# Filler GpSimd memsets placed between the indirect row gathers, with a closing wait on their semaphore

A Trainium2 kernel in raw Bass, reviewed for correctness before it was run.

## The reference

~~~python
import numpy as np
import jax
import jax.numpy as jnp
def _softmax(x, axis=-1):
    return jax.nn.softmax(x, axis=axis)
def _gelu(x):
    return jax.nn.gelu(x, approximate=True)
def _silu(x):
    return jax.nn.silu(x)
def _sigmoid(x):
    return jax.nn.sigmoid(x)
def _layernorm(x, axis=-1, eps=1e-05):
    m = jnp.mean(x, axis=axis, keepdims=True)
    v = jnp.var(x, axis=axis, keepdims=True)
    return (x - m) / jnp.sqrt(v + eps)
def _scatter_add(tgt, idx, src, axis=0):
    return tgt.at[idx].add(src)
def _segment_sum(src, seg, n):
    return jax.ops.segment_sum(src, seg, n)
kernel_name = 'mk_dlrm_tower_d1_rec_r8_f0e18f'
def setup_inputs(seed: int=0):
    np.random.seed(seed)
    _w = jnp.asarray
    def _rec_inputs():
        import jax
        import jax.numpy as jnp
        _tk = jax.random.key(seed)
        dense_ctx = jax.random.normal(jax.random.fold_in(_tk, 190), (512, 16), jnp.float32)
        ids = jnp.stack([jax.random.randint(jax.random.fold_in(_tk, 200 + f), (512,), 0, v, jnp.int32) for f, v in enumerate([1250, 125000, 125000, 125000, 12500, 125000, 1000, 1250, 125000, 1000, 1000, 125000, 1250, 1250, 1250, 125000, 1000, 1000, 12500, 125000, 125000, 1250, 1250, 12500, 1250, 12500, 1000, 1000, 1000, 1250, 1250, 125000, 1250, 1250, 12500, 12500, 125000, 125000, 1250, 1000, 125000, 12500, 1000, 12500, 1000, 125000, 12500, 1250, 1250, 12500])], axis=1)
        tbl_0 = 0.05 * jax.random.normal(jax.random.fold_in(_tk, 500 + 0), (1250, 16), jnp.float32)
        tbl_1 = 0.05 * jax.random.normal(jax.random.fold_in(_tk, 500 + 1), (125000, 16), jnp.float32)
        tbl_2 = 0.05 * jax.random.normal(jax.random.fold_in(_tk, 500 + 2), (125000, 16), jnp.float32)
        tbl_3 = 0.05 * jax.random.normal(jax.random.fold_in(_tk, 500 + 3), (125000, 16), jnp.float32)
        tbl_4 = 0.05 * jax.random.normal(jax.random.fold_in(_tk, 500 + 4), (12500, 16), jnp.float32)
        tbl_5 = 0.05 * jax.random.normal(jax.random.fold_in(_tk, 500 + 5), (125000, 16), jnp.float32)
        tbl_6 = 0.05 * jax.random.normal(jax.random.fold_in(_tk, 500 + 6), (1000, 16), jnp.float32)
        tbl_7 = 0.05 * jax.random.normal(jax.random.fold_in(_tk, 500 + 7), (1250, 16), jnp.float32)
        tbl_8 = 0.05 * jax.random.normal(jax.random.fold_in(_tk, 500 + 8), (125000, 16), jnp.float32)
        tbl_9 = 0.05 * jax.random.normal(jax.random.fold_in(_tk, 500 + 9), (1000, 16), jnp.float32)
        tbl_10 = 0.05 * jax.random.normal(jax.random.fold_in(_tk, 500 + 10), (1000, 16), jnp.float32)
        tbl_11 = 0.05 * jax.random.normal(jax.random.fold_in(_tk, 500 + 11), (125000, 16), jnp.float32)
        tbl_12 = 0.05 * jax.random.normal(jax.random.fold_in(_tk, 500 + 12), (1250, 16), jnp.float32)
        tbl_13 = 0.05 * jax.random.normal(jax.random.fold_in(_tk, 500 + 13), (1250, 16), jnp.float32)
        tbl_14 = 0.05 * jax.random.normal(jax.random.fold_in(_tk, 500 + 14), (1250, 16), jnp.float32)
        tbl_15 = 0.05 * jax.random.normal(jax.random.fold_in(_tk, 500 + 15), (125000, 16), jnp.float32)
        tbl_16 = 0.05 * jax.random.normal(jax.random.fold_in(_tk, 500 + 16), (1000, 16), jnp.float32)
        tbl_17 = 0.05 * jax.random.normal(jax.random.fold_in(_tk, 500 + 17), (1000, 16), jnp.float32)
        tbl_18 = 0.05 * jax.random.normal(jax.random.fold_in(_tk, 500 + 18), (12500, 16), jnp.float32)
        tbl_19 = 0.05 * jax.random.normal(jax.random.fold_in(_tk, 500 + 19), (125000, 16), jnp.float32)
        tbl_20 = 0.05 * jax.random.normal(jax.random.fold_in(_tk, 500 + 20), (125000, 16), jnp.float32)
        tbl_21 = 0.05 * jax.random.normal(jax.random.fold_in(_tk, 500 + 21), (1250, 16), jnp.float32)
        tbl_22 = 0.05 * jax.random.normal(jax.random.fold_in(_tk, 500 + 22), (1250, 16), jnp.float32)
        tbl_23 = 0.05 * jax.random.normal(jax.random.fold_in(_tk, 500 + 23), (12500, 16), jnp.float32)
        tbl_24 = 0.05 * jax.random.normal(jax.random.fold_in(_tk, 500 + 24), (1250, 16), jnp.float32)
        tbl_25 = 0.05 * jax.random.normal(jax.random.fold_in(_tk, 500 + 25), (12500, 16), jnp.float32)
        tbl_26 = 0.05 * jax.random.normal(jax.random.fold_in(_tk, 500 + 26), (1000, 16), jnp.float32)
        tbl_27 = 0.05 * jax.random.normal(jax.random.fold_in(_tk, 500 + 27), (1000, 16), jnp.float32)
        tbl_28 = 0.05 * jax.random.normal(jax.random.fold_in(_tk, 500 + 28), (1000, 16), jnp.float32)
        tbl_29 = 0.05 * jax.random.normal(jax.random.fold_in(_tk, 500 + 29), (1250, 16), jnp.float32)
        tbl_30 = 0.05 * jax.random.normal(jax.random.fold_in(_tk, 500 + 30), (1250, 16), jnp.float32)
        tbl_31 = 0.05 * jax.random.normal(jax.random.fold_in(_tk, 500 + 31), (125000, 16), jnp.float32)
        tbl_32 = 0.05 * jax.random.normal(jax.random.fold_in(_tk, 500 + 32), (1250, 16), jnp.float32)
        tbl_33 = 0.05 * jax.random.normal(jax.random.fold_in(_tk, 500 + 33), (1250, 16), jnp.float32)
        tbl_34 = 0.05 * jax.random.normal(jax.random.fold_in(_tk, 500 + 34), (12500, 16), jnp.float32)
        tbl_35 = 0.05 * jax.random.normal(jax.random.fold_in(_tk, 500 + 35), (12500, 16), jnp.float32)
        tbl_36 = 0.05 * jax.random.normal(jax.random.fold_in(_tk, 500 + 36), (125000, 16), jnp.float32)
        tbl_37 = 0.05 * jax.random.normal(jax.random.fold_in(_tk, 500 + 37), (125000, 16), jnp.float32)
        tbl_38 = 0.05 * jax.random.normal(jax.random.fold_in(_tk, 500 + 38), (1250, 16), jnp.float32)
        tbl_39 = 0.05 * jax.random.normal(jax.random.fold_in(_tk, 500 + 39), (1000, 16), jnp.float32)
        tbl_40 = 0.05 * jax.random.normal(jax.random.fold_in(_tk, 500 + 40), (125000, 16), jnp.float32)
        tbl_41 = 0.05 * jax.random.normal(jax.random.fold_in(_tk, 500 + 41), (12500, 16), jnp.float32)
        tbl_42 = 0.05 * jax.random.normal(jax.random.fold_in(_tk, 500 + 42), (1000, 16), jnp.float32)
        tbl_43 = 0.05 * jax.random.normal(jax.random.fold_in(_tk, 500 + 43), (12500, 16), jnp.float32)
        tbl_44 = 0.05 * jax.random.normal(jax.random.fold_in(_tk, 500 + 44), (1000, 16), jnp.float32)
        tbl_45 = 0.05 * jax.random.normal(jax.random.fold_in(_tk, 500 + 45), (125000, 16), jnp.float32)
        tbl_46 = 0.05 * jax.random.normal(jax.random.fold_in(_tk, 500 + 46), (12500, 16), jnp.float32)
        tbl_47 = 0.05 * jax.random.normal(jax.random.fold_in(_tk, 500 + 47), (1250, 16), jnp.float32)
        tbl_48 = 0.05 * jax.random.normal(jax.random.fold_in(_tk, 500 + 48), (1250, 16), jnp.float32)
        tbl_49 = 0.05 * jax.random.normal(jax.random.fold_in(_tk, 500 + 49), (12500, 16), jnp.float32)
        _rk = jax.random.fold_in(_tk, 7)
        W_top1 = 0.0283866 * jax.random.normal(jax.random.fold_in(_tk, 801), (1241, 512), jnp.float32)
        W_top2 = 0.0441942 * jax.random.normal(jax.random.fold_in(_tk, 802), (512, 256), jnp.float32)
        W_top3 = 0.0625 * jax.random.normal(jax.random.fold_in(_tk, 803), (256, 1), jnp.float32)
        b_top1 = jnp.zeros((512,), jnp.float32)
        b_top2 = jnp.zeros((256,), jnp.float32)
        return (dense_ctx, ids, tbl_0, tbl_1, tbl_2, tbl_3, tbl_4, tbl_5, tbl_6, tbl_7, tbl_8, tbl_9, tbl_10, tbl_11, tbl_12, tbl_13, tbl_14, tbl_15, tbl_16, tbl_17, tbl_18, tbl_19, tbl_20, tbl_21, tbl_22, tbl_23, tbl_24, tbl_25, tbl_26, tbl_27, tbl_28, tbl_29, tbl_30, tbl_31, tbl_32, tbl_33, tbl_34, tbl_35, tbl_36, tbl_37, tbl_38, tbl_39, tbl_40, tbl_41, tbl_42, tbl_43, tbl_44, tbl_45, tbl_46, tbl_47, tbl_48, tbl_49, W_top1, b_top1, W_top2, b_top2, W_top3)
    dense_ctx, ids, tbl_0, tbl_1, tbl_2, tbl_3, tbl_4, tbl_5, tbl_6, tbl_7, tbl_8, tbl_9, tbl_10, tbl_11, tbl_12, tbl_13, tbl_14, tbl_15, tbl_16, tbl_17, tbl_18, tbl_19, tbl_20, tbl_21, tbl_22, tbl_23, tbl_24, tbl_25, tbl_26, tbl_27, tbl_28, tbl_29, tbl_30, tbl_31, tbl_32, tbl_33, tbl_34, tbl_35, tbl_36, tbl_37, tbl_38, tbl_39, tbl_40, tbl_41, tbl_42, tbl_43, tbl_44, tbl_45, tbl_46, tbl_47, tbl_48, tbl_49, W_top1, b_top1, W_top2, b_top2, W_top3 = _rec_inputs()
    def _L0_rec_setup():
        import jax, jax.numpy as jnp
        import numpy as np
        _NUM_FIELDS = 50
        _I_IDX, _J_IDX = np.triu_indices(_NUM_FIELDS, k=1)
        key = jax.random.key(seed)
        x = jax.random.normal(key, (2048, _NUM_FIELDS, 16), dtype=jnp.float32)
        return {'x': x}
    _L0_rec_all = _L0_rec_setup()
    _L0_rec_in = {k: v for k, v in _L0_rec_all.items() if k in ()}
    del _L0_rec_all
    return {'dense_ctx': dense_ctx, 'ids': ids, 'tbl_0': tbl_0, 'tbl_1': tbl_1, 'tbl_2': tbl_2, 'tbl_3': tbl_3, 'tbl_4': tbl_4, 'tbl_5': tbl_5, 'tbl_6': tbl_6, 'tbl_7': tbl_7, 'tbl_8': tbl_8, 'tbl_9': tbl_9, 'tbl_10': tbl_10, 'tbl_11': tbl_11, 'tbl_12': tbl_12, 'tbl_13': tbl_13, 'tbl_14': tbl_14, 'tbl_15': tbl_15, 'tbl_16': tbl_16, 'tbl_17': tbl_17, 'tbl_18': tbl_18, 'tbl_19': tbl_19, 'tbl_20': tbl_20, 'tbl_21': tbl_21, 'tbl_22': tbl_22, 'tbl_23': tbl_23, 'tbl_24': tbl_24, 'tbl_25': tbl_25, 'tbl_26': tbl_26, 'tbl_27': tbl_27, 'tbl_28': tbl_28, 'tbl_29': tbl_29, 'tbl_30': tbl_30, 'tbl_31': tbl_31, 'tbl_32': tbl_32, 'tbl_33': tbl_33, 'tbl_34': tbl_34, 'tbl_35': tbl_35, 'tbl_36': tbl_36, 'tbl_37': tbl_37, 'tbl_38': tbl_38, 'tbl_39': tbl_39, 'tbl_40': tbl_40, 'tbl_41': tbl_41, 'tbl_42': tbl_42, 'tbl_43': tbl_43, 'tbl_44': tbl_44, 'tbl_45': tbl_45, 'tbl_46': tbl_46, 'tbl_47': tbl_47, 'tbl_48': tbl_48, 'tbl_49': tbl_49, 'W_top1': W_top1, 'b_top1': b_top1, 'W_top2': W_top2, 'b_top2': b_top2, 'W_top3': W_top3}
def reference(dense_ctx, ids, tbl_0, tbl_1, tbl_2, tbl_3, tbl_4, tbl_5, tbl_6, tbl_7, tbl_8, tbl_9, tbl_10, tbl_11, tbl_12, tbl_13, tbl_14, tbl_15, tbl_16, tbl_17, tbl_18, tbl_19, tbl_20, tbl_21, tbl_22, tbl_23, tbl_24, tbl_25, tbl_26, tbl_27, tbl_28, tbl_29, tbl_30, tbl_31, tbl_32, tbl_33, tbl_34, tbl_35, tbl_36, tbl_37, tbl_38, tbl_39, tbl_40, tbl_41, tbl_42, tbl_43, tbl_44, tbl_45, tbl_46, tbl_47, tbl_48, tbl_49, W_top1, b_top1, W_top2, b_top2, W_top3):
    import jax
    import jax.numpy as jnp
    def _L0_rec_ref(x):
        import jax, jax.numpy as jnp
        import numpy as np
        _NUM_FIELDS = 50
        _I_IDX, _J_IDX = np.triu_indices(_NUM_FIELDS, k=1)
        gram = jnp.einsum('bid,bjd->bij', x, x)
        return gram[:, _I_IDX, _J_IDX]
    e = jnp.stack([tbl_0[ids[:, 0]], tbl_1[ids[:, 1]], tbl_2[ids[:, 2]], tbl_3[ids[:, 3]], tbl_4[ids[:, 4]], tbl_5[ids[:, 5]], tbl_6[ids[:, 6]], tbl_7[ids[:, 7]], tbl_8[ids[:, 8]], tbl_9[ids[:, 9]], tbl_10[ids[:, 10]], tbl_11[ids[:, 11]], tbl_12[ids[:, 12]], tbl_13[ids[:, 13]], tbl_14[ids[:, 14]], tbl_15[ids[:, 15]], tbl_16[ids[:, 16]], tbl_17[ids[:, 17]], tbl_18[ids[:, 18]], tbl_19[ids[:, 19]], tbl_20[ids[:, 20]], tbl_21[ids[:, 21]], tbl_22[ids[:, 22]], tbl_23[ids[:, 23]], tbl_24[ids[:, 24]], tbl_25[ids[:, 25]], tbl_26[ids[:, 26]], tbl_27[ids[:, 27]], tbl_28[ids[:, 28]], tbl_29[ids[:, 29]], tbl_30[ids[:, 30]], tbl_31[ids[:, 31]], tbl_32[ids[:, 32]], tbl_33[ids[:, 33]], tbl_34[ids[:, 34]], tbl_35[ids[:, 35]], tbl_36[ids[:, 36]], tbl_37[ids[:, 37]], tbl_38[ids[:, 38]], tbl_39[ids[:, 39]], tbl_40[ids[:, 40]], tbl_41[ids[:, 41]], tbl_42[ids[:, 42]], tbl_43[ids[:, 43]], tbl_44[ids[:, 44]], tbl_45[ids[:, 45]], tbl_46[ids[:, 46]], tbl_47[ids[:, 47]], tbl_48[ids[:, 48]], tbl_49[ids[:, 49]]], axis=1)
    z = _L0_rec_ref(e)
    z = z.reshape(z.shape[0], -1)
    h = jnp.concatenate([z, dense_ctx], axis=1)
    h = jnp.maximum(h @ W_top1 + b_top1, 0.0)
    h = jnp.maximum(h @ W_top2 + b_top2, 0.0)
    y = h @ W_top3
    return y
_drawn_inputs = setup_inputs
def setup_inputs(seed=0):
    import zlib
    import numpy as np
    out = dict(_drawn_inputs(seed))
    spreads = {'b_top1': (0.0, 0.1), 'b_top2': (0.0, 0.1)}
    factors = {'tbl_0': 5.47,
     'tbl_1': 4.897,
     'tbl_2': 4.37,
     'tbl_3': 4.44,
     'tbl_4': 4.58,
     'tbl_5': 4.837,
     'tbl_6': 4.315,
     'tbl_7': 4.59,
     'tbl_8': 4.895,
     'tbl_9': 4.638,
     'tbl_10': 4.604,
     'tbl_11': 4.541,
     'tbl_12': 4.307,
     'tbl_13': 4.873,
     'tbl_14': 4.717,
     'tbl_15': 4.489,
     'tbl_16': 4.89,
     'tbl_17': 4.095,
     'tbl_18': 4.721,
     'tbl_19': 5.069,
     'tbl_20': 4.494,
     'tbl_21': 4.711,
     'tbl_22': 4.774,
     'tbl_23': 5.031,
     'tbl_24': 4.527,
     'tbl_25': 4.565,
     'tbl_26': 4.634,
     'tbl_27': 5.207,
     'tbl_28': 4.58,
     'tbl_29': 4.836,
     'tbl_30': 4.932,
     'tbl_31': 5.642,
     'tbl_32': 5.038,
     'tbl_33': 4.625,
     'tbl_34': 5.383,
     'tbl_35': 4.492,
     'tbl_36': 4.617,
     'tbl_37': 4.506,
     'tbl_38': 4.659,
     'tbl_39': 4.278,
     'tbl_40': 4.789,
     'tbl_41': 5.145,
     'tbl_42': 4.726,
     'tbl_43': 4.671,
     'tbl_44': 4.854,
     'tbl_45': 4.564,
     'tbl_46': 4.642,
     'tbl_47': 4.179,
     'tbl_48': 4.746,
     'tbl_49': 4.822}
    for name, (base, spread) in spreads.items():
        noise = np.random.default_rng([zlib.crc32(name.encode()), seed]).standard_normal(out[name].shape)
        drawn = base * np.exp(spread * noise) if base else spread * noise
        out[name] = jnp.asarray(drawn.astype(out[name].dtype))
    for name, factor in factors.items():
        out[name] = (out[name] * factor).astype(out[name].dtype)
    return out
~~~

## The kernel before

This version passed the check below.

~~~python
import itertools
from contextlib import ExitStack
import numpy as np
import concourse.bass as bass
from concourse import mybir
P = 128
B = 512
TILES = B // P
F = 50
D = 16
W = 2 * D
ROWS = [1250, 125000, 125000, 125000, 12500, 125000, 1000, 1250, 125000, 1000, 1000, 125000, 1250,
        1250, 1250, 125000, 1000, 1000, 12500, 125000, 125000, 1250, 1250, 12500, 1250, 12500, 1000,
        1000, 1000, 1250, 1250, 125000, 1250, 1250, 12500, 12500, 125000, 125000, 1250, 1000, 125000,
        12500, 1000, 12500, 1000, 125000, 12500, 1250, 1250, 12500]
R = 10
SMALL = [f for f in range(F) if ROWS[f] <= R * P]
LARGE = [f for f in range(F) if ROWS[f] > R * P]
SLOTS = SMALL + LARGE
NS = len(SMALL)
NL = len(LARGE)
H1 = 512
H2 = 256
Q = 4
QP = P // Q
SIDE = 64
HJ = QP // 2
J = HJ // 2
CH = 12
GC = CH + 1
XS = 1
YS = XS + CH
MS = YS + CH
HALF = NL // 2
UPPER = NS - 1
MID = UPPER + NS
LATE = MID + CH
COLS = LATE + CH - 1
WIDE = SIDE - 1
XB = COLS - WIDE
TAIL = 4
CUT = YS - TAIL
SC = 3
WC = 3 * SC
NWC = -(-NS // WC)
NSC = -(-NS // SC)
ROUND = 1.5 * 2 ** 23
TABLE_PARTS = [(0, SC), (SC, 3 * SC), (3 * SC, 6 * SC), (6 * SC, NS)]
def field_groups(size):
    return [(a, min(a + size, NS)) for a in range(0, NS, size)]
def build_tower(nc, quotients, ids, ids_t, extra, small, w1, w2, b2, w3, iota_in, out, *tables):
    f32 = mybir.dt.float32
    bf16 = mybir.dt.bfloat16
    i32 = mybir.dt.int32
    ALU = mybir.AluOpType
    ACT = mybir.ActivationFunctionType
    AX = mybir.AxisListType
    ctx = ExitStack()
    with ctx:
        def sb(name, shape, dt=f32):
            return ctx.enter_context(nc.sbuf_tensor(name, shape, dt))
        def ps(name, shape):
            return ctx.enter_context(nc.psum_tensor(name, shape, f32))
        def sem(name):
            return ctx.enter_context(nc.semaphore(name))
        ids_sb = sb("ids_sb", [P, TILES, F], i32)
        ids_t_sb = sb("ids_t_sb", [NS, B], i32)
        iota = sb("iota", [P, 3 + R])
        table = sb("table", [P, NS, R * D])
        w1_sb = sb("w1_sb", [P, CH, H1])
        w2_sb = sb("w2_sb", [P, H1 // P, H2])
        b2_sb = sb("b2_sb", [1, H2])
        w3_sb = sb("w3_sb", [P, H2])
        zero = sb("zero", [P, 1])
        quot_f = sb("quot_f", [NS, B])
        quot_t = sb("quot_t", [P, B], bf16)
        wide = sb("wide", [P, 2, NS * P], bf16)
        quot = sb("quot", [P, TILES, NS])
        rem = sb("rem", [P, TILES, NS])
        mask = sb("mask", [P, TILES, NS, R])
        onehot = sb("onehot", [P, 2, NS, P])
        picked = sb("picked", [P, 3, SC, D, R])
        fixed = sb("fixed", [P, 2, 2 * NS - 1, W])
        moving = sb("moving", [P, TILES, MS, W])
        scols = sb("scols", [P, 2, QP, COLS])
        mcols = sb("mcols", [P, 2, QP, MS])
        blocks = sb("blocks", [P, 2, QP, MS, Q])
        z = sb("z", [P, TILES, CH, P])
        ones = sb("ones", [1, P])
        h1t = sb("h1t", [P, H1 // P, P])
        h2w = sb("h2w", [P, H2])
        y = sb("y", [P, TILES])
        gram = ps("gram", [P, Q, 512])
        p1 = ps("p1", [P, H1])
        pt = ps("pt", [P, 2 * H2])
        psm = ps("psm", [P, 2, 512])
        ids_loaded = sem("ids_loaded")
        ids_t_loaded = sem("ids_t_loaded")
        consts_loaded = sem("consts_loaded")
        tables_loaded = [sem(f"tables_loaded{n}") for n in range(len(TABLE_PARTS))]
        w1_loaded = sem("w1_loaded")
        w2_loaded = sem("w2_loaded")
        extra_loaded = sem("extra_loaded")
        cleared = sem("cleared")
        tail_gathered = sem("tail_gathered")
        mid_gathered = [sem(f"mid_gathered{t}") for t in range(TILES)]
        late_gathered = [sem(f"late_gathered{t}") for t in range(TILES)]
        quot_stored = sem("quot_stored")
        wide_loaded = [sem(f"wide_loaded{t}") for t in range(TILES)]
        quot_ready = sem("quot_ready")
        ones_ready = sem("ones_ready")
        zero_ready = sem("zero_ready")
        wide_ready = sem("wide_ready")
        rows_made = sem("rows_made")
        rows_used = sem("rows_used")
        folded = sem("folded")
        padded = sem("padded")
        smalls_placed = sem("smalls_placed")
        small_cols = sem("small_cols")
        mid_cols = sem("mid_cols")
        late_cols = sem("late_cols")
        mid_upper = sem("mid_upper")
        late_upper = sem("late_upper")
        zeroed = sem("zeroed")
        mid_blocks = [sem(f"mid_blocks{n}") for n in range(2)]
        late_blocks = [sem(f"late_blocks{n}") for n in range(2)]
        y_made = sem("y_made")
        x_made = sem("x_made")
        y_copied = [sem(f"y_copied{n}") for n in range(2)]
        x_copied = [sem(f"x_copied{n}") for n in range(2)]
        pair_copied = [sem(f"pair_copied{n}") for n in range(2)]
        sums_made = sem("sums_made")
        h1t_ready = sem("h1t_ready")
        tail_sums = [sem(f"tail_sums{k}") for k in range(H1 // P)]
        tail_ready = [sem(f"tail_ready{k}") for k in range(H1 // P)]
        p2_made = sem("p2_made")
        y_ready = sem("y_ready")
        stored = sem("stored")
        dve_step = sem("dve_step")
        block = ctx.enter_context(nc.Block())
        top_mask = iota[:, 2 + R:3 + R]
        def gram_out(bank, cols, j, a, b):
            g = gram[SIDE * (j // HJ):SIDE * (j // HJ) + cols, bank + j % HJ // J, 0:QP * GC]
            return g.rearrange("p (c q j) -> p c q j", c=GC, q=Q)[:, a:b, :, j % J]
        def diagonal(copy, t, q, a, b):
            return copy(blocks[QP * q:QP * (q + 1), t % 2, :, a:b, q], mcols[QP * q:QP * (q + 1), t % 2, :, a:b])
        def unload(copy, t, half, h, bank, a, b, chunk):
            g = gram[SIDE * half:SIDE * half + WIDE, bank:bank + 2, 0:QP * GC].rearrange("p n (c j) -> p c n j", c=GC)
            to = z[SIDE * h:SIDE * h + WIDE, t, chunk:chunk + (b - a) // 2, SIDE * half:SIDE * (half + 1)]
            return copy(to.rearrange("p k (n j) -> p k n j", n=2),
                        g[:, 1 + a:1 + b].rearrange("p (k h) n j -> p k h n j", h=2)[:, :, h])
        def unload_pair(copy, t, half):
            return copy(z[SIDE:SIDE + 1, t, 0, SIDE * half:SIDE * (half + 1)].rearrange("p (n j) -> p n j", n=2),
                        gram[SIDE * half:SIDE * half + 1, 0:2, 0:QP])
        def hidden_sums(t, k):
            if t < TILES - 1:
                return p1[:, P * k:P * (k + 1)]
            return (psm[:, 0, 0:P], psm[:, 1, 0:P], p1[:, 0:P], gram[:, 2, 0:P])[k]
        @block.sync
        def _(sp):
            sp.dma_start(ids_sb[:], ids).then_inc(ids_loaded, 16)
            sp.dma_start(ids_t_sb[:], ids_t).then_inc(ids_t_loaded, 16)
            sp.dma_start(iota[:], iota_in).then_inc(consts_loaded, 16)
            def load_table(n):
                a, b = TABLE_PARTS[n]
                sp.dma_start(table[:, a:b, :], small.rearrange("p (s c) -> p s c", s=NS)[:, a:b, :]
                             ).then_inc(tables_loaded[n], 16)
            def load_wide(t):
                if t >= 2:
                    sp.wait_ge(wide_ready, NWC * (t - 1))
                sp.dma_start(wide[:, t % 2, :], quotients[t:t + 1].to_broadcast([P, NS * P])
                             ).then_inc(wide_loaded[t], 16)
            load_table(0)
            sp.wait_ge(quot_ready, 1)
            sp.dma_start(quotients.rearrange("t (s b) -> s t b", s=NS),
                         quot_t[0:NS, :].rearrange("s (t b) -> s t b", t=TILES)).then_inc(quot_stored, 16)
            sp.wait_ge(quot_stored, 16)
            load_wide(0)
            for n in range(1, len(TABLE_PARTS)):
                load_table(n)
            load_wide(1)
            sp.dma_start(w1_sb[:], w1.rearrange("p (c n) -> p c n", c=CH)).then_inc(w1_loaded, 16)
            for side in range(2):
                sp.dma_start(z[SIDE * side + WIDE:SIDE * (side + 1)], extra[side:side + 1]).then_inc(extra_loaded, 16)
            sp.dma_start(w2_sb[:], w2.rearrange("(k p) n -> p k n", p=P)).then_inc(w2_loaded, 16)
            sp.dma_start(b2_sb[:], b2).then_inc(w2_loaded, 16)
            sp.dma_start(w3_sb[:], w3.to_broadcast([P, H2])).then_inc(w2_loaded, 16)
            load_wide(2)
            load_wide(3)
            sp.wait_ge(y_ready, TILES)
            sp.dma_start(out.rearrange("(p t) o -> p (t o)", t=TILES), y[:]).then_inc(stored, 16)
            sp.wait_ge(stored, 16)
        @block.gpsimd
        def _(pool):
            pool.wait_ge(ids_loaded, 16)
            for t in range(TILES):
                for n in range(HALF):
                    nc.gpsimd.indirect_dma_start(
                        moving[:, t, YS + n, 0:D], None, tables[n],
                        bass.IndirectOffsetOnAxis(ap=ids_sb[:, t, NS + n:NS + n + 1], axis=0),
                    ).then_inc(mid_gathered[t], 16)
                for n in range(HALF):
                    nc.gpsimd.indirect_dma_start(
                        moving[:, t, XS + n, 0:D], None, tables[HALF + n],
                        bass.IndirectOffsetOnAxis(ap=ids_sb[:, t, NS + HALF + n:NS + HALF + n + 1], axis=0),
                    ).then_inc(tail_gathered if t == TILES - 1 and XS + n >= CUT else late_gathered[t], 16)
        @block.scalar
        def _(act):
            act.wait_ge(zero_ready, 1)
            nc.scalar.copy(fixed[:, :, UPPER:, D:], zero[:].unsqueeze(2).unsqueeze(3).to_broadcast(
                [P, 2, NS, D])).then_inc(padded, 1)
            nc.scalar.copy(fixed[:, :, 0:UPPER, 0:D], zero[:].unsqueeze(2).unsqueeze(3).to_broadcast(
                [P, 2, UPPER, D])).then_inc(padded, 1)
            nc.scalar.copy(moving[:, :, 0, 0:D], zero[:].unsqueeze(2).to_broadcast([P, TILES, D])).then_inc(padded, 1)
            for n in range(2):
                nc.scalar.copy(blocks[:, n], zero[:].unsqueeze(2).unsqueeze(3).to_broadcast(
                    [P, QP, MS, Q])).then_inc(zeroed, 1)
            def place_smalls(t):
                act.wait_ge(folded, NSC * (t + 1))
                act.wait_ge(padded, 3)
                nc.scalar.copy(moving[:, t, YS:, D:], fixed[:, t % 2, UPPER:UPPER + CH, 0:D]).then_inc(smalls_placed, 1)
                nc.scalar.copy(moving[:, t, 0:YS, D:], fixed[:, t % 2, UPPER + CH + 1:, 0:D]).then_inc(smalls_placed, 1)
                if t >= 2:
                    act.wait_ge(small_cols, t - 1)
                nc.scalar.copy(fixed[:, t % 2, 0:UPPER, D:], fixed[:, t % 2, UPPER + 1:, 0:D]).then_inc(smalls_placed, 1)
            def raise_mid(t):
                act.wait_ge(mid_cols, t + 1)
                if t >= 2:
                    act.wait_ge(y_made, 2 * (t - 1))
                    act.wait_ge(x_made, 2 * (t - 1))
                act.wait_ge(zeroed, min(t, 1) + 1)
                for q in range(2):
                    diagonal(nc.scalar.copy, t, q, YS, MS).then_inc(mid_blocks[0], 1)
                nc.scalar.activation(scols[:, t % 2, :, MID:LATE], mcols[:, t % 2, :, YS:], ACT.Copy,
                                     scale=top_mask).then_inc(mid_upper, 1)
            def raise_late(t, a, b):
                n = t + (2 if a else 1)
                act.wait_ge(late_cols, n)
                for q in range(2):
                    diagonal(nc.scalar.copy, t, q, a, b).then_inc(late_blocks[0], 1)
                first, last = max(a, XS), min(b, YS - 1)
                if a:
                    act.wait_ge(x_made, 2 * n - 2)
                nc.scalar.activation(scols[:, t % 2, :, LATE + first - XS:LATE + last - XS],
                                     mcols[:, t % 2, :, first:last], ACT.Copy, scale=top_mask).then_inc(late_upper, 1)
            def unload_y(t):
                act.wait_ge(y_made, 2 * (t + 1))
                for h in range(2):
                    unload(nc.scalar.copy, t, 0, h, 2, 0, CH, 0).then_inc(y_copied[0], 1)
            def unload_x(t, a, b):
                act.wait_ge(x_made, 2 * (t + (2 if a else 1)))
                for h in range(2):
                    unload(nc.scalar.copy, t, 0, h, 0, a, b, (CH + a) // 2).then_inc(x_copied[0], 1)
                if not a:
                    act.wait_ge(y_copied[0], 2 * (t + 1))
                    unload_pair(nc.scalar.copy, t, 0).then_inc(pair_copied[0], 1)
            def hidden(t):
                act.wait_ge(sums_made, t + 1)
                if t >= 1:
                    act.wait_ge(p2_made, t)
                nc.scalar.activation(h1t[:], p1[:].rearrange("p (k b) -> p k b", b=P), ACT.Relu).then_inc(h1t_ready, 1)
            def hidden_part(k):
                act.wait_ge(tail_sums[k], 1)
                if k == 0:
                    act.wait_ge(p2_made, TILES - 1)
                nc.scalar.activation(h1t[:, k, :], hidden_sums(TILES - 1, k), ACT.Relu).then_inc(tail_ready[k], 1)
            place_smalls(0)
            raise_mid(0)
            unload_y(0)
            raise_late(0, 0, YS)
            place_smalls(1)
            unload_x(0, 0, CH)
            raise_mid(1)
            unload_y(1)
            hidden(0)
            place_smalls(2)
            raise_late(1, 0, YS)
            unload_x(1, 0, CH)
            raise_mid(2)
            hidden(1)
            unload_y(2)
            place_smalls(3)
            raise_late(2, 0, YS)
            unload_x(2, 0, CH)
            hidden(2)
            raise_mid(3)
            unload_y(3)
            raise_late(3, 0, CUT)
            unload_x(3, 0, CH - TAIL)
            raise_late(3, CUT, YS)
            unload_x(3, CH - TAIL, CH)
            hidden_part(0)
            hidden_part(2)
        @block.vector
        def _(dve):
            steps = [0]
            def step(ins):
                steps[0] += 1
                ins.then_inc(dve_step, 1)
                dve.wait_ge(dve_step, steps[0])
            nc.vector.memset(ones[:], 1.0).then_inc(ones_ready, 1)
            nc.vector.memset(zero[:], 0.0).then_inc(zero_ready, 1)
            step(nc.vector.memset(quot_t[:], 0.0))
            dve.wait_ge(ids_t_loaded, 16)
            step(nc.vector.tensor_scalar(quot_f[:], ids_t_sb[:], -(R - 1) / 2, 1.0 / R, ALU.add, ALU.mult))
            nc.vector.tensor_scalar(quot_t[0:NS, :], quot_f[:], ROUND, -ROUND, ALU.add, ALU.add).then_inc(quot_ready, 1)
            dve.wait_ge(ids_loaded, 16)
            step(nc.vector.tensor_scalar(quot[:], ids_sb[:, :, 0:NS], -(R - 1) / 2, 1.0 / R, ALU.add, ALU.mult))
            step(nc.vector.tensor_scalar(quot[:], quot[:], ROUND, -ROUND, ALU.add, ALU.add))
            step(nc.vector.scalar_tensor_tensor(rem[:], quot[:], -float(R), ids_sb[:, :, 0:NS],
                                                ALU.mult, ALU.add))
            for r in range(R):
                ins = nc.vector.tensor_scalar(mask[:, :, :, r], rem[:], float(r), None, ALU.is_equal)
            step(ins)
            def fold(t, u):
                m = NSC * t + u
                a, b = field_groups(SC)[u]
                dve.wait_ge(rows_used, m + 1)
                if m == 0:
                    dve.wait_ge(padded, 3)
                if t >= 2 and u == 0:
                    dve.wait_ge(smalls_placed, 3 * (t - 1))
                nc.vector.tensor_reduce(fixed[:, t % 2, UPPER + a:UPPER + b, 0:D], picked[:, m % 3, 0:b - a], AX.X,
                                        ALU.add).then_inc(folded, 1)
            def pick(t, u):
                m = NSC * t + u
                a, b = field_groups(SC)[u]
                k = b - a
                dve.wait_ge(rows_made, m + 1)
                if m >= 3:
                    dve.wait_ge(folded, m - 2)
                nc.vector.tensor_tensor(picked[:, m % 3, 0:k],
                                        psm[:, m % 2, 0:k * R * D].rearrange("p (f r d) -> p f d r", r=R, d=D),
                                        mask[:, t, a:b, :].unsqueeze(2).to_broadcast([P, k, D, R]),
                                        ALU.mult).then_inc(rows_used, 1)
            def onehots(t, u):
                a, b = field_groups(WC)[u]
                if t == 0:
                    dve.wait_ge(consts_loaded, 16)
                if u == 0:
                    dve.wait_ge(wide_loaded[t], 16)
                    if t >= 2:
                        dve.wait_ge(rows_made, NSC * (t - 1))
                nc.vector.tensor_scalar(onehot[:, t % 2, a:b, :],
                                        wide[:, t % 2, P * a:P * b].rearrange("p (f b) -> p f b", b=P),
                                        iota[:, 0:1], None, ALU.is_equal).then_inc(wide_ready, 1)
            def smalls(t, first, last):
                for u in range(first, last):
                    pick(t, u)
                    fold(t, u)
            def turn_smalls(t):
                dve.wait_ge(smalls_placed, 3 * (t + 1))
                if t >= 2:
                    dve.wait_ge(y_made, 2 * (t - 1))
                    dve.wait_ge(x_made, 2 * (t - 1))
                nc.vector.transpose(scols[:, t % 2, :, 0:MID].rearrange("p j s -> p s j"),
                                    fixed[:, t % 2]).then_inc(small_cols, 1)
            def turn_mid(t):
                dve.wait_ge(mid_gathered[t], 16 * HALF)
                nc.vector.transpose(mcols[:, t % 2, :, YS:].rearrange("p j s -> p s j"),
                                    moving[:, t, YS:]).then_inc(mid_cols, 1)
                dve.wait_ge(zeroed, min(t, 1) + 1)
                dve.wait_ge(mid_cols, t + 1)
                for q in range(2, Q):
                    diagonal(nc.vector.tensor_copy, t, q, YS, MS).then_inc(mid_blocks[1], 1)
            def turn_late(t, a, b):
                if a:
                    dve.wait_ge(tail_gathered, 16 * (b - a))
                else:
                    dve.wait_ge(late_gathered[t], 16 * (b - XS))
                nc.vector.transpose(mcols[:, t % 2, :, a:b].rearrange("p j s -> p s j"),
                                    moving[:, t, a:b]).then_inc(late_cols, 1)
                dve.wait_ge(late_cols, t + (2 if a else 1))
                for q in range(2, Q):
                    diagonal(nc.vector.tensor_copy, t, q, a, b).then_inc(late_blocks[1], 1)
            def unload_y(t):
                dve.wait_ge(y_made, 2 * (t + 1))
                for h in range(2):
                    unload(nc.vector.tensor_copy, t, 1, h, 2, 0, CH, 0).then_inc(y_copied[1], 1)
            def unload_x(t, a, b):
                dve.wait_ge(x_made, 2 * (t + (2 if a else 1)))
                for h in range(2):
                    unload(nc.vector.tensor_copy, t, 1, h, 0, a, b, (CH + a) // 2).then_inc(x_copied[1], 1)
                if not a:
                    dve.wait_ge(y_copied[1], 2 * (t + 1))
                    unload_pair(nc.vector.tensor_copy, t, 1).then_inc(pair_copied[1], 1)
            def hidden_part(k):
                dve.wait_ge(tail_sums[k], 1)
                dve.wait_ge(p2_made, TILES - 1)
                nc.vector.tensor_scalar(h1t[:, k, :], hidden_sums(TILES - 1, k), 0.0, None,
                                        ALU.max).then_inc(tail_ready[k], 1)
            def last_layer(t):
                if t == 0:
                    dve.wait_ge(w2_loaded, 48)
                dve.wait_ge(p2_made, t + 1)
                nc.vector.scalar_tensor_tensor(h2w[:], pt[:, H2 * (t % 2):H2 * (t % 2 + 1)], 0.0, w3_sb[:],
                                               ALU.max, ALU.mult, accum_out=y[:, t:t + 1]).then_inc(y_ready, 1)
            for u in range(NWC):
                onehots(0, u)
            smalls(0, 0, 6)
            onehots(1, 0)
            smalls(0, 6, NSC)
            onehots(1, 1)
            smalls(1, 0, 1)
            turn_smalls(0)
            onehots(1, 2)
            turn_mid(0)
            smalls(1, 1, 4)
            unload_y(0)
            smalls(1, 4, 6)
            turn_late(0, 0, YS)
            smalls(1, 6, NSC)
            onehots(2, 0)
            turn_smalls(1)
            unload_x(0, 0, CH)
            smalls(2, 0, 1)
            onehots(2, 1)
            smalls(2, 1, 3)
            onehots(2, 2)
            turn_mid(1)
            smalls(2, 3, 5)
            unload_y(1)
            smalls(2, 5, 8)
            turn_late(1, 0, YS)
            smalls(2, 8, NSC)
            onehots(3, 0)
            turn_smalls(2)
            unload_x(1, 0, CH)
            onehots(3, 1)
            smalls(3, 0, 3)
            onehots(3, 2)
            last_layer(0)
            turn_mid(2)
            smalls(3, 3, 5)
            unload_y(2)
            smalls(3, 5, NSC)
            turn_smalls(3)
            last_layer(1)
            turn_late(2, 0, YS)
            unload_x(2, 0, CH)
            dve.wait_ge(x_made, 4)
            nc.vector.memset(scols[:, 1, :, LATE + CUT - XS:], 0.0).then_inc(cleared, 1)
            turn_mid(3)
            last_layer(2)
            unload_y(3)
            turn_late(3, 0, CUT)
            unload_x(3, 0, CH - TAIL)
            turn_late(3, CUT, YS)
            unload_x(3, CH - TAIL, CH)
            hidden_part(1)
            hidden_part(3)
            last_layer(3)
        @block.tensor
        def _(pe):
            def select(t, u):
                m = NSC * t + u
                a, b = field_groups(SC)[u]
                if m >= 2:
                    pe.wait_ge(rows_used, m - 1)
                pe.wait_ge(wide_ready, NWC * t + -(-b // WC))
                for n, piece in enumerate(TABLE_PARTS):
                    if t == 0 and a == piece[0]:
                        pe.wait_ge(tables_loaded[n], 16)
                for f in range(a, b):
                    ins = nc.tensor.matmul(psm[:, m % 2, (f - a) * R * D:(f - a + 1) * R * D],
                                           onehot[:, t % 2, f, :], table[:, f, :], start=True, stop=True)
                ins.then_inc(rows_made, 1)
            def product_y(t):
                pe.wait_ge(small_cols, t + 1)
                pe.wait_ge(mid_upper, t + 1)
                for n in range(2):
                    pe.wait_ge(mid_blocks[n], 2 * (t + 1))
                    if t >= 1:
                        pe.wait_ge(y_copied[n], 2 * t)
                for j in range(HJ):
                    for half in range(2):
                        g = HJ * half + j
                        ins = nc.tensor.matmul(gram_out(2, WIDE, g, 1, GC), scols[:, t % 2, g, 0:WIDE],
                                               blocks[:, t % 2, g, YS:, :], start=True, stop=True)
                        if j == HJ - 1:
                            ins.then_inc(y_made, 1)
            def product_x(t, a, b):
                n = t + (2 if a else 1)
                pe.wait_ge(late_upper, n)
                if t == TILES - 1 and not a:
                    pe.wait_ge(cleared, 1)
                for half in range(2):
                    pe.wait_ge(late_blocks[half], 2 * n)
                    if t >= 1:
                        pe.wait_ge(x_copied[half], 2 * (n - 1))
                        pe.wait_ge(pair_copied[half], t + (1 if a else 0))
                for j in range(HJ):
                    for half in range(2):
                        g = HJ * half + j
                        ins = nc.tensor.matmul(gram_out(0, WIDE, g, a, b), scols[:, t % 2, g, XB:],
                                               blocks[:, t % 2, g, a:b, :], start=True, stop=True)
                        if j == HJ - 1:
                            ins.then_inc(x_made, 1)
            def chunk_sum(t, c, k, first, last):
                return nc.tensor.matmul(hidden_sums(t, k), w1_sb[:, c, P * k:P * (k + 1)], z[:, t, c, :],
                                        start=first, stop=last)
            def first_layer(t):
                for n in range(2):
                    pe.wait_ge(y_copied[n], 2 * (t + 1))
                if t == 0:
                    pe.wait_ge(w1_loaded, 16)
                    pe.wait_ge(extra_loaded, 32)
                else:
                    pe.wait_ge(h1t_ready, t)
                half = CH // 2
                whole = CH if t < TILES - 1 else CH - TAIL // 2
                order = [*range(1, half), 0, *range(half, CH)]
                for n, c in enumerate(order[:whole]):
                    if c == 0:
                        for side in range(2):
                            pe.wait_ge(pair_copied[side], t + 1)
                            pe.wait_ge(x_copied[side], 2 * (t + 1))
                    if n == 0 and whole == CH:
                        nc.tensor.matmul(p1[:], quot_t[SIDE:SIDE + 1, 0:P], quot_t[SIDE:SIDE + 1, :],
                                         start=True, stop=False)
                    for k in range(H1 // P):
                        ins = chunk_sum(t, c, k, n == 0 and whole < CH, n == CH - 1 and k == H1 // P - 1)
                    if n == CH - 1:
                        ins.then_inc(sums_made, 1)
                    yield
                for k in range(H1 // P if whole < CH else 0):
                    if k == 0:
                        for side in range(2):
                            pe.wait_ge(x_copied[side], 2 * (t + 2))
                    for c in order[whole:]:
                        ins = chunk_sum(t, c, k, False, c == CH - 1)
                    ins.then_inc(tail_sums[k], 1)
                yield
            def chunks(layer, count):
                for _ in range(count):
                    next(layer)
            def second_layer(t):
                if t == 0:
                    pe.wait_ge(w2_loaded, 48)
                if t >= 2:
                    pe.wait_ge(y_ready, t - 1)
                sums = pt[:, H2 * (t % 2):H2 * (t % 2 + 1)]
                nc.tensor.matmul(sums, ones[:], b2_sb[:], start=True, stop=False)
                if t < TILES - 1:
                    pe.wait_ge(h1t_ready, t + 1)
                for k in range(H1 // P):
                    if t == TILES - 1:
                        pe.wait_ge(tail_ready[k], 1)
                    ins = nc.tensor.matmul(sums, h1t[:, k, :], w2_sb[:, k, :],
                                           start=False, stop=(k == H1 // P - 1))
                ins.then_inc(p2_made, 1)
            def selections(t, first, last):
                for u in range(first, last):
                    select(t, u)
            pe.wait_ge(ones_ready, 1)
            selections(0, 0, NSC)
            selections(1, 0, 4)
            product_y(0)
            selections(1, 4, 7)
            layer0 = first_layer(0)
            chunks(layer0, 2)
            select(1, 7)
            chunks(layer0, 1)
            select(1, 8)
            chunks(layer0, 2)
            product_x(0, 0, YS)
            selections(2, 0, 3)
            chunks(layer0, 2)
            select(2, 3)
            chunks(layer0, 2)
            select(2, 4)
            chunks(layer0, 2)
            product_y(1)
            chunks(layer0, 1)
            select(2, 5)
            layer1 = first_layer(1)
            chunks(layer1, 1)
            select(2, 6)
            chunks(layer1, 1)
            second_layer(0)
            select(2, 7)
            chunks(layer1, 2)
            select(2, 8)
            chunks(layer1, 1)
            product_x(1, 0, YS)
            select(3, 0)
            chunks(layer1, 2)
            select(3, 1)
            chunks(layer1, 1)
            select(3, 2)
            chunks(layer1, 2)
            select(3, 3)
            chunks(layer1, 1)
            select(3, 4)
            chunks(layer1, 1)
            product_y(2)
            second_layer(1)
            selections(3, 5, 7)
            layer2 = first_layer(2)
            chunks(layer2, 1)
            select(3, 7)
            chunks(layer2, 2)
            select(3, 8)
            chunks(layer2, 2)
            product_x(2, 0, YS)
            chunks(layer2, 7)
            second_layer(2)
            product_y(3)
            layer3 = first_layer(3)
            chunks(layer3, 5)
            product_x(3, 0, CUT)
            chunks(layer3, 2)
            product_x(3, CUT, YS)
            chunks(layer3, 4)
            second_layer(3)
def pair_index(i, j):
    return i * (2 * F - i - 1) // 2 + j - i - 1
def weight_rows():
    pairs = F * (F - 1) // 2
    bias, zero = pairs + D, pairs + D + 1
    rows = np.full((P, CH), zero)
    fixed = ([(i, False) for i in range(1, NS)] + [(i, True) for i in range(NS)] + [(i, True) for i in range(NS, F - 1)])
    for first, slots, chunk in ((0, range(YS, MS), 0), (XB, range(XS, YS), CH // 2)):
        for p in range(WIDE):
            i, up = fixed[first + p]
            for n, s in enumerate(slots):
                if up:
                    j = NS + s - YS if s >= YS else NS + HALF + s - XS
                else:
                    j = s - YS if s >= YS else CH + 1 + s
                if (j < i) if not up and s >= YS else (i < j):
                    rows[SIDE * (n % 2) + p, chunk + n // 2] = pair_index(*sorted((SLOTS[i], SLOTS[j])))
    rows[SIDE, 0] = pair_index(*sorted((SLOTS[CH], SLOTS[CH + 1])))
    rows[WIDE] = pairs + np.arange(CH)
    rows[P - 1, :D - CH + 1] = np.append(pairs + np.arange(CH, D), bias)
    return rows
def kernel(**inputs):
    import concourse.bacc as bacc
    from concourse.bass_utils import run_bass_kernel_spmd
    a = {k: np.asarray(v) for k, v in inputs.items()}
    w1 = np.concatenate([a["W_top1"], a["b_top1"][None], np.zeros((1, H1), np.float32)])
    order = np.arange(P).reshape(Q, Q, J).transpose(1, 0, 2).reshape(P)
    ids = a["ids"][:, SLOTS].reshape(P, TILES, F)[order]
    packed = [np.concatenate([a[f"tbl_{f}"].reshape(-1, R * D),
                              np.zeros((P - ROWS[f] // R, R * D), np.float32)]) for f in SMALL]
    dense = np.concatenate([a["dense_ctx"].reshape(P, TILES, D).transpose(2, 1, 0), np.ones((1, TILES, P), np.float32),
                            np.zeros((2 * CH - D - 1, TILES, P), np.float32)])
    arrays = {
        "ids": ids.reshape(P, TILES * F),
        "ids_t": ids[:, :, :NS].transpose(2, 1, 0).reshape(NS, B),
        "extra": dense.reshape(2, CH, TILES, P).transpose(0, 2, 1, 3).reshape(2, TILES * CH * P),
        "small": np.stack(packed, 1).reshape(P, NS * R * D),
        "w1": w1[weight_rows()].reshape(P, CH * H1),
        "w2": a["W_top2"],
        "b2": a["b_top2"][None],
        "w3": a["W_top3"].reshape(1, H2),
        "iota": np.concatenate([np.arange(P)[:, None], np.tile(np.arange(R), (P, 1)), -np.arange(P)[:, None],
                                (np.arange(P)[:, None] % W < D)], 1).astype(np.float32),
    }
    arrays = {f"in_{name}": np.ascontiguousarray(x) for name, x in arrays.items()}
    nc = bacc.Bacc("TRN2", target_bir_lowering=False, num_devices=1)
    args = []
    for name, x in arrays.items():
        args.append(nc.dram_tensor(name, x.shape, mybir.dt.from_np(x.dtype), kind="ExternalInput").ap())
    out = nc.dram_tensor("y_out", (B, 1), mybir.dt.float32, kind="ExternalOutput").ap()
    tabs = []
    for f in LARGE:
        arrays[f"tbl_{f}"] = x = np.ascontiguousarray(a[f"tbl_{f}"])
        tabs.append(nc.dram_tensor(f"tbl_{f}", x.shape, mybir.dt.from_np(x.dtype), kind="ExternalInput").ap())
    args[2] = args[2].rearrange("p (t c b) -> p t c b", c=CH, t=TILES)
    args[0] = args[0].rearrange("p (t f) -> p t f", t=TILES)
    quotients = nc.dram_tensor("quotients", (TILES, NS * P), mybir.dt.bfloat16, kind="Internal").ap()
    build_tower(nc, quotients, *args, out, *tabs)
    return run_bass_kernel_spmd(nc, [arrays], core_ids=[0]).results[0]["y_out"]
~~~

## The change

The GpSimd queue issues 96 indirect gathers of embedding rows back to back. The change routes them through one helper, `gather`, which follows each gather with a small memset of a scratch tile, `spacer`, so that the gathers are spaced out on the queue. Destinations, tables, index columns and completion semaphores are meant to stay exactly as they were. A new semaphore, `spaced`, counts the memsets, and the queue waits for all of them before it ends.

~~~diff
--- before.py
+++ after.py
@@ -89,8 +89,9 @@
         ones = sb("ones", [1, P])
         h1t = sb("h1t", [P, H1 // P, P])
         h2w = sb("h2w", [P, H2])
         y = sb("y", [P, TILES])
+        spacer = sb("spacer", [P, P])
         gram = ps("gram", [P, Q, 512])
         p1 = ps("p1", [P, H1])
         pt = ps("pt", [P, 2 * H2])
         psm = ps("psm", [P, 2, 512])
@@ -136,8 +137,9 @@
         p2_made = sem("p2_made")
         y_ready = sem("y_ready")
         stored = sem("stored")
         dve_step = sem("dve_step")
+        spaced = sem("spaced")
         block = ctx.enter_context(nc.Block())
         top_mask = iota[:, 2 + R:3 + R]
         def gram_out(bank, cols, j, a, b):
             g = gram[SIDE * (j // HJ):SIDE * (j // HJ) + cols, bank + j % HJ // J, 0:QP * GC]
@@ -191,20 +193,22 @@
             sp.dma_start(out.rearrange("(p t) o -> p (t o)", t=TILES), y[:]).then_inc(stored, 16)
             sp.wait_ge(stored, 16)
         @block.gpsimd
         def _(pool):
+            def gather(t, slot, table, field, landed):
+                nc.gpsimd.indirect_dma_start(
+                    moving[:, t, slot, 0:D], None, table,
+                    bass.IndirectOffsetOnAxis(ap=ids_sb[:, t, field:field + 1], axis=0),
+                ).then_inc(landed, 16)
+                nc.gpsimd.memset(spacer[:], 0.0).then_inc(spaced, 1)
             pool.wait_ge(ids_loaded, 16)
             for t in range(TILES):
                 for n in range(HALF):
-                    nc.gpsimd.indirect_dma_start(
-                        moving[:, t, YS + n, 0:D], None, tables[n],
-                        bass.IndirectOffsetOnAxis(ap=ids_sb[:, t, NS + n:NS + n + 1], axis=0),
-                    ).then_inc(mid_gathered[t], 16)
+                    gather(t, YS + n, tables[n], NS + n, mid_gathered[t])
                 for n in range(HALF):
-                    nc.gpsimd.indirect_dma_start(
-                        moving[:, t, XS + n, 0:D], None, tables[HALF + n],
-                        bass.IndirectOffsetOnAxis(ap=ids_sb[:, t, NS + HALF + n:NS + HALF + n + 1], axis=0),
-                    ).then_inc(tail_gathered if t == TILES - 1 and XS + n >= CUT else late_gathered[t], 16)
+                    gather(t, XS + n, tables[HALF + n], NS + HALF + n,
+                           tail_gathered if t == TILES - 1 and XS + n >= CUT else late_gathered[t])
+            pool.wait_ge(spaced, TILES * NL)
         @block.scalar
         def _(act):
             act.wait_ge(zero_ready, 1)
             nc.scalar.copy(fixed[:, :, UPPER:, D:], zero[:].unsqueeze(2).unsqueeze(3).to_broadcast(
~~~

## The check

The check is the build for the chip, then a run in the instruction-level simulator with its race detector on. The run must end, and the outputs must be finite and agree with the reference within bounds. The ways it can end:

A. it passes
B. a data race: two accesses to the same memory (SBUF, PSUM or DRAM) that nothing orders, a PSUM bank conflict among them
C. a semaphore race: a wait that different increments can meet, or an increment or clear that is not ordered with a wait and can change what the wait sees
D. deadlock or hang: instructions wait on each other for ever, whether the build finds the cycle, the simulator stops, or the run times out
E. NaN or inf turns up in an output or on the way
F. wrong values: finite, but they differ from the reference by more than the check allows
G. a read of memory that was never written or still holds another tile's data, or an access out of bounds
H. the build refuses the kernel: no space, an operand or instruction that the hardware rules do not allow, or a check of the builder such as low-precision accumulation
I. the chip stops the program with an error

## The review, before the run

**Gather rewrite.** `NL` is 24 (fourteen tables of 125000 rows and ten of 12500), so `HALF` is 12 and `NS` is 26.
- The mid loop passes `YS + n`, `tables[n]`, `NS + n` and `mid_gathered[t]`. The late loop passes `XS + n`, `tables[HALF + n]`, `NS + HALF + n`. These are the old expressions.
- The index slice `ids_sb[:, t, field:field + 1]` is the old slice, still behind `pool.wait_ge(ids_loaded, 16)`.
- The choice between `tail_gathered` and `late_gathered[t]` is unchanged. With `CUT = 9`, tile 3 puts slots 1 to 8 on `late_gathered[3]` (128) and slots 9 to 12 on `tail_gathered` (64). `turn_late` waits for `16 * (b - XS)` = 128 and `16 * (b - a)` = 64.
- `mid_gathered[t]` reaches 192, and `turn_mid` waits for 192. Safe.

**New semaphore.** `spaced` is raised once per memset, 4 × 24 = 96 times. Its only wait is `pool.wait_ge(spaced, TILES * NL)`, also 96, so only the full total meets it. Nothing clears it. The wait comes last on the queue and asks only for increments from memsets that precede it there, so it adds no cycle. Four tables, four tiles and the single names leave the semaphore count below the 256 on the core, of which some are reserved.

**Space.** The SBUF tensors before the change come to about 209,000 bytes per partition. The largest are `onehot` 26,624, `blocks` 25,600, `w1_sb` and `z` 24,576 each, and `scols` 18,944. `spacer` adds 512 bytes, about 209,500 in all. The Trainium skill's SBUF page leaves about 208 KiB (212,992 bytes) after the descriptor scratch, so it fits with roughly 3 KiB to spare.

**Operands and numerics.** A float32 memset of `[128, 128]` in SBUF is an ordinary GpSimd operation and touches no PSUM. `spacer` is never read, so no output value and no NaN can come from it.

**Order of the memsets among themselves.** This place deserves the least trust. All 96 run `nc.gpsimd.memset(spacer[:], 0.0).then_inc(spaced, 1)` on the same bytes of all 128 partitions. Between memset n and memset n + 1 there is only an indirect DMA issue, which waits for neither. The increment is attached, but nobody observes it until the wait for 96 at the end.

Each adjacent pair is therefore a write after write that only queue position orders. The Trainium skill's GPSIMD page says that consecutive Pool instructions are no barrier and that completion gates only what waits on the semaphore. On silicon each core rewrites its own 16 partitions with the same zeros, so the stored bytes would be right. A detector that looks at addresses and semaphore order does not weigh that.

The rest of the kernel treats same-engine overwrites as needing a wait:
- `step(nc.vector.memset(quot_t[:], 0.0))` comes before the VectorE write of `quot_t[0:NS, :]`.
- `act.wait_ge(zeroed, ...)` comes before ScalarE overwrites its own zeros in `blocks`.
- `act.wait_ge(y_copied[0], 2 * (t + 1))` comes before `unload_pair` rewrites a row of `z` that ScalarE itself wrote.

The possible counterexamples do not hold:
- The ten `mask` writes are disjoint.
- Successive writes of `h2w` have later VectorE self-waits between them, such as `dve.wait_ge(mid_cols, t + 1)` in `turn_mid(2)`.

So the version that passed does not show that the detector accepts an unwaited same-engine overwrite. The remaining route to a pass is a detector that takes program order within one engine as enough for write after write. A wait for `spaced` at the previous count before each memset, or disjoint slices of `spacer`, would close the question.

Chances: A 0.36, B 0.57, C 0.02, D 0.01, E 0.00, F 0.01, G 0.01, H 0.02, I 0.00.

Forecast: B.

## The result

The version failed with a data race.

~~~text
RaceCondition: Single-core race (core 0)
WRITE(spacer) without proper synchronization with prior op WRITE(spacer) which is Pool instruction #6, but this WRITE is only synchronized with Pool instructions through #4.
Prior Instruction I-83 :  PL Memset out=[dt.float32@spacer_set:[[128, 128], [1, 128]]] mode=Const constant=0  update:S[spaced]++1
Current Instruction I-87 :  PL Memset out=[dt.float32@spacer_set:[[128, 128], [1, 128]]] mode=Const constant=0  update:S[spaced]++1
~~~

## The repair

A later version passed the same check. Against the failing version:

~~~diff
--- before.py
+++ after.py
@@ -194,12 +194,16 @@
             sp.wait_ge(stored, 16)
         @block.gpsimd
         def _(pool):
+            ticks = [0]
             def gather(t, slot, table, field, landed):
                 nc.gpsimd.indirect_dma_start(
                     moving[:, t, slot, 0:D], None, table,
                     bass.IndirectOffsetOnAxis(ap=ids_sb[:, t, field:field + 1], axis=0),
                 ).then_inc(landed, 16)
+                if ticks[0]:
+                    pool.wait_ge(spaced, ticks[0])
                 nc.gpsimd.memset(spacer[:], 0.0).then_inc(spaced, 1)
+                ticks[0] += 1
             pool.wait_ge(ids_loaded, 16)
             for t in range(TILES):
                 for n in range(HALF):
~~~

## Which parts matter

Each of these was run through the same check:

- only the part of the repair at lines 197 to 197 (from `def gather(t, slot, table, field, landed):`) of the failing version: failed with a data race, as before

## Why

The helper `gather` ends every call with `nc.gpsimd.memset(spacer[:], 0.0).then_inc(spaced, 1)`. It runs 24 times for each of the four tiles, so 96 memsets write the same `[128, 128]` float32 region. In the failing version the only wait on `spaced` is `pool.wait_ge(spaced, TILES * NL)`, which stands after all 96.

An increment orders nothing until some instruction waits for it. Between one memset and the next, the code puts only the next `indirect_dma_start`, whose semaphore is one of `mid_gathered`, `late_gathered` or `tail_gathered`. The Pool queue waits on none of these. So when the next memset is issued, nothing says that the previous one has completed.

The message states exactly this. Both instructions are `PL Memset` on `spacer_set`, each with `update:S[spaced]++1` and neither with a wait. The earlier one is Pool instruction #6, while the later one is synchronized only through #4. The race is a write after write on one engine. The detector did not take queue position as order between these two, although no other engine touches `spacer`.

The repair keeps a build-time count, `ticks = [0]`. Before each memset but the first, it emits `pool.wait_ge(spaced, ticks[0])`, and `ticks[0] += 1` follows the memset. With k memsets already issued, the wait is for k. Only these memsets raise `spaced`, and at most k increments can have arrived, so the wait is met only when all k have completed. Each write then has a completion-based edge from every earlier one, which cures the missing order rather than hiding it.

The wait cannot hang, since it asks only for increments from memsets that precede it on the same queue. The wait for 96 at the end still matches the total.

Of the repair's lines, the wait does the work, and the count and its increment give it its value. `if ticks[0]:` skips only the case with no earlier memset. The part that adds `ticks = [0]` alone was run and still raced, as it must: it is a Python list that emits no instruction. The part with the wait and the increment was not run without `ticks = [0]`; it would refer to a name that does not exist. The gather's own arguments and semaphores are the same in both versions and have no part in the fault.

The evidence leaves some points open. It does not say which instruction #4 is, what synchronized the queue through #4, or which gather calls I-83 and I-87 belong to. Giving each memset its own slice of `spacer` should also remove the overlap; that was not run. The kernel before the change has no GpSimd memsets, and it passed.

## On a chip

Probably only the checker objects. The Trainium skill's GPSIMD page says that each Pool core serves its own 16 partitions of every instruction and starts the next when its share is finished, so the same core rewrites the same bytes with the same zeros, and the code never reads `spacer`. No chip run is shown.

## The review in hindsight

The forecast was right, and for the right cause. The deciding step was to ask what stands between memset n and memset n + 1 and to find "only an indirect DMA issue, which waits for neither", with the increment unobserved until the wait for 96.

The second useful step was to test whether the version that passed ever relied on queue position for a same-engine overwrite. It checked `quot_t`, `blocks`, `z`, `mask` and `h2w`, and found a wait or disjoint bytes in each. That weakened the main argument for a pass.

It also separated the bytes, which it argued would come out right on silicon, from the ordering, which is what the detector judges. The first remedy it offered, a wait for `spaced` at the previous count before each memset, is the repair that later passed. One gap shows: the survey left out TensorE, where the version that passed does write the same bytes again with no wait between, as in the four matmuls of `second_layer` that accumulate into `sums` for tiles 0 to 2. Its statement that the passing version shows no unwaited same-engine overwrite is therefore too broad, though the forecast did not suffer. The 0.36 left on a pass reflected the one thing the code could not settle: whether the detector accepts program order on one engine.

## What to carry to other kernels

When a change adds a repeated write to one scratch buffer by an engine other than TensorE, look for a wait or an explicit drain between each two writes, even if they sit on one engine's queue and nothing reads the buffer. A `then_inc` gives no order until something waits on it, and one wait after the loop orders none of the writes inside it against one another. In the run above the race detector reported two identical memsets on the Pool queue, and waiting for the running count before each memset let the check pass.
